# A change to a kernel

A Trainium2 kernel in raw Bass. Each change is traced through the code before it is run; then its result is given, and at the end why.

## The inputs

From the reference program:

~~~python
kernel_name = 'mk_lm_tower_d2_tok_ids512_r4_a0b03f'
~~~

The reference program's inputs, by name, type and shape:

~~~text
x: int32 [4, 512]
itok_BS_0_4999: int32 [4, 512]
fside_BS_numeric_value: float32 [4, 512]
mask_BS_i1_0: int32 [4, 512]
L0_tok_event_table: float32 [5000, 128]
L0_tok_value_table: float32 [1250, 128]
L0_tok_w1: float32 [1, 64]
L0_tok_b1: float32 [64]
L0_tok_w2: float32 [64, 128]
L0_tok_b2: float32 [128]
L0_attn_Wq: float32 [128, 128]
L0_attn_bq: float32 [128]
L0_attn_Wk: float32 [128, 128]
L0_attn_bk: float32 [128]
L0_attn_Wv: float32 [128, 128]
L0_attn_bv: float32 [128]
L0_attn_Wo: float32 [128, 128]
L0_attn_bo: float32 [128]
L0_ffn_Wq: float32 [128, 1024]
L0_ffn_bq: float32 [1024]
L0_ffn_keys: float32 [8, 2, 64, 64]
L0_ffn_w_down: float32 [4096, 128]
L0_ffn_w_up: float32 [4096, 128]
L1_attn_w_q: float32 [128, 512]
L1_attn_w_k: float32 [128, 512]
L1_attn_w_v: float32 [128, 512]
L1_attn_w_out: float32 [512, 128]
L1_attn_b_out: float32 [128]
L1_ffn_gate_weight: float32 [128, 16]
L1_ffn_w1: float32 [16, 128, 128]
L1_ffn_b1: float32 [16, 128]
L1_ffn_w2: float32 [16, 128, 128]
L1_ffn_b2: float32 [16, 128]
~~~

## The kernel

This version passes the check below. Parts that the changes do not touch are left out, as marked.

~~~python
import concourse.bass as bass
from concourse import mybir
from contextlib import ExitStack
def tower(nc, x_idx, val_idx, num_rows, mask_idx, event_table, value_table, tok_w1, tok_b1, tok_w2b2,
          a0_wqkv, a0_bqkv, a0_wo, a0_bo, pk_wqT, pk_bq, pk_keys, pk_down, pk_up,
          a1_wq, a1_wk, a1_wv, a1_wo, a1_bo, moe_gate, moe_w1, moe_b1, moe_w2, moe_b2, out):
    F32, F16, F32R = mybir.dt.float32, mybir.dt.float16, mybir.dt.float32r
    I32, U32, U16 = mybir.dt.int32, mybir.dt.uint32, mybir.dt.uint16
    ALU, ACT, AX = mybir.AluOpType, mybir.ActivationFunctionType, mybir.AxisListType
    ds = bass.ds
    P = 128
    B, S, D = 4, 512, 128
    TPB = S // P
    NT = B * TPB
    EPS = 1e-5
    HD = tok_w1.shape[0]
    H = 8
    UNITS = H * TPB
    DH0 = D // H
    AUG = 32
    HPG = P // AUG
    DH1 = 64
# ... lines 23 to 25 left out
    HALF = P // 2
# ... lines 27 to 29 left out
    P_UNIT = 1024.0
    NG = NV // 4
# ... lines 32 to 40 stand in the diff
            return ctx.enter_context(nc.sbuf_tensor(name, shape, dt))
        def sem(name):
            return ctx.enter_context(nc.semaphore(name))
        bank = [ctx.enter_context(nc.psum_tensor(f"bank{i}", [P, 512], F32))[:, :] for i in range(2)]
        quad = ctx.enter_context(nc.psum_tensor("quad", [P, 4, 512], F32))
        bank += [quad[:, i, :] for i in range(4)]
        bank += [ctx.enter_context(nc.psum_tensor(f"bank{i}", [P, 512], F32))[:, :] for i in (6, 7)]
        uvpT16 = bank[7].bitcast(F16)[:, 256:256 + 4 * P].rearrange("p (n t) -> p n t", n=4)
        h = sb("h", [P, NT * D])
        ident = sb("ident", [P, P])
        ones = sb("ones", [P, P])
        mhalf = sb("mhalf", [P, TPB * H])
        phalf = sb("phalf", [P, TPB * H])
        def h_tile(t):
            return h[:, ds(t * D, D)]
# ... lines 56 to 59 left out
        xn = sb("xn", [P, TPB, D])
        xnT = sb("xnT", [P, S])
        w2b2 = sb("w2b2", [HD + 1, D])
        bo0 = sb("bo0", [1, D])
        bo1 = sb("bo1", [1, D])
        gate_w = sb("gate_w", [P, NE])
        b1e = sb("b1e", [P, NE])
# ... lines 67 to 74 stand in the diff
        wu = wu_t[:].rearrange("p (v d) -> p v d", v=NV)
        class Scope:
            def __init__(self):
                self.stack = ExitStack()
            def sb(self, name, shape, dt=F32):
                return self.stack.enter_context(nc.sbuf_tensor(name, shape, dt))
            def close(self):
                self.stack.close()
        class AttentionMemory:
            def __init__(self, n, sc, k_parts):
                self.qT = sc.sb(n + "_qT", [P, H, S], F32R)
                self.kT = sc.sb(n + "_kT", [P, k_parts, H, S], F32R)
                self.v = sc.sb(n + "_v", [P, TPB, H, P], F32R)
                self.eT = sc.sb(n + "_eT", [P, 2, 2, TPB, S], F32R)
                self.e = sc.sb(n + "_e", [P, 3, S])
                self.en = sc.sb(n + "_en", [P, 3, S])
                self.negmax = sc.sb(n + "_negmax", [P, 4])
                self.rowsum = sc.sb(n + "_rowsum", [P, 4])
                self.rrec = sc.sb(n + "_rrec", [P, 4])
        num_b, tanhT = wd_t[0:HD, 0:B * S], wd_t[0:HD + 1, B * S:2 * B * S]
        ev_rows, vv_rows = wu_t[:, 0:NT * D], wu_t[:, NT * D:2 * NT * D]
        idx_e = sb("idx_e", [P, NT], I32)
        idx_v = sb("idx_v", [P, NT], I32)
        mask_i = sb("mask_i", [P, NT], I32)
        mask_f = sb("mask_f", [P, NT])
# ... lines 100 to 118 stand in the diff
        vals_t = sC.sb("vals", [P, NV * P])
        vals = vals_t[:].rearrange("p (v t) -> p v t", v=NV)
# ... lines 121 to 159 left out
        mD = AttentionMemory("a1", sD, 2)
        oT1 = sD.sb("oT1", [P, H, S])
# ... lines 162 to 176 left out
        affT = sE.sb("affT", [P, S])[:]
        work = sE.sb("work", [P, S])[:]
        gT = sE.sb("gT", [P, S])[:]
        gN = sE.sb("gN", [P, S])[:]
        top8 = sE.sb("top8", [P, 8])
# ... lines 182 to 188 stand in the diff
        tanh_done, emb_ps, h_ready = sem("tanh_done"), sem("emb_ps"), sem("h_ready")
        out_dma = sem("out_dma")
        class LN:
            def __init__(self, n):
# ... lines 193 to 195 left out
                self.ps = sem(n + "_xnT_in_psum")
                self.sb = sem(n + "_xnT_in_sbuf")
        lnB, lnC, lnD, lnE = LN("lnB"), LN("lnC"), LN("lnD"), LN("lnE")
        class ATT:
            def __init__(self, n, mem, oT, group, scale):
                self.mem, self.oT, self.group, self.scale = mem, oT, group, scale
                self.groups = H // group
                self.qk = sem(n + "_logits_in_psum")
                self.mx = sem(n + "_max_ready")
                self.ex = sem(n + "_exp_done")
                self.rc = sem(n + "_sum_inverted")
                self.nr = sem(n + "_exp_normalised")
                self.tr = sem(n + "_expT_in_psum")
                self.hi = sem(n + "_expT_hi")
                self.lo = sem(n + "_expT_lo")
                self.pv = sem(n + "_pv_done")
# ... lines 212 to 223 stand in the diff
        sc_ps, sc_sb, idx_rdy, i8e_rdy = sem("scores_in_psum"), sem("scores_in_sbuf"), sem("first_indices"), sem("indices_expanded")
        best, pexp, uvp_rdy = sem("best_ready"), sem("pexp"), sem("uvp_ready")
# ... lines 226 to 229 left out
        lg_ps, lg_exp_in, lg_exp, aff_rdy = sem("gate_in_psum"), sem("gate_exp_in"), sem("gate_exp"), sem("aff_ready")
        affT_ps, affT_sb, gT_rdy, gN_ps, gN_rdy = sem("affT_in_psum"), sem("affT_in_sbuf"), sem("gT_ready"), sem("gN_in_psum"), sem("gN_ready")
# ... lines 232 to 237 stand in the diff
            sp.dma_start(idx_e[:], x_idx).then_inc(ld_idx, 16)
            sp.dma_start(idx_v[:], val_idx).then_inc(ld_idx, 16)
            sp.dma_start(mask_i[:], mask_idx).then_inc(ld_tok, 16)
            sp.dma_start(num_b, num_rows.partition_broadcast(HD)).then_inc(ld_tok, 16)
# ... lines 242 to 255 stand in the diff
            sp.dma_start(wu_t[:], pk_up).then_inc(ld_exp, 16)
            sp.wait_ge(a0.add, B)
            sp.dma_start(vals_t[:, 0:1024], pk_wqT).then_inc(ld_pk, 16)
            sp.dma_start(vals_t[:, 1024:2048], pk_keys).then_inc(ld_pk, 16)
            sp.wait_ge(relu_rdy, NT * NV // IG)
            sp.dma_start(wq1, a1_wq).then_inc(ld_a1, 16)
            sp.dma_start(wk1, a1_wk).then_inc(ld_a1, 16)
            sp.dma_start(wv1, a1_wv).then_inc(ld_a1, 16)
            sp.wait_ge(ffn_add, NT)
            sp.dma_start(wo1[:], a1_wo.rearrange("p (h d) -> p h d", h=H)).then_inc(ld_wo1, 16)
            sp.dma_start(w1_flat, moe_w1).then_inc(ld_moe, 16)
            sp.dma_start(w2_flat, moe_w2).then_inc(ld_moe, 16)
            for n, b in enumerate((1, 2, 3, 0)):
                sp.wait_ge(seq_done, n + 1)
                sp.dma_start(out[b].rearrange("(j p) d -> p j d", p=P),
                             h[:, b * S:(b + 1) * S].rearrange("p (j d) -> p j d", j=TPB)).then_inc(out_dma, 16)
            sp.wait_ge(out_dma, 16 * B)
        @block.gpsimd
        def _(pool):
            nc.gpsimd.memset(ident[:], 0.0)
            nc.gpsimd.memset(ones[:], 1.0)
            nc.gpsimd.memset(mhalf[:], -0.5)
            nc.gpsimd.memset(phalf[:], 0.5)
# ... lines 279 to 293 stand in the diff
            def normalise(a, b):
                m = a.mem
                for s in range(UNITS):
                    pool.wait_ge(a.rc, b * UNITS + s + 1)
                    if s >= 3:
                        pool.wait_ge(a.tr, b * UNITS + s - 2)
# ... lines 300 to 318 stand in the diff
            nc.gpsimd.iota(iota8[:], [[1, TOP], [0, HK]], base=0, channel_multiplier=0,
                           allow_small_or_imprecise_dtypes=True)
            nc.gpsimd.tensor_copy(ident16[:], ident[:])
            nc.gpsimd.memset(psp[:], 0.0)
            nc.gpsimd.memset(ones_r[:].bitcast(F32), 1.0).then_inc(consts, 1)
            def weigh_second(t):
                for n, (c, k, slot) in enumerate(((0, 0, 2), (0, 1, 0), (1, 1, 1), (2, 1, 0), (3, 1, 1))):
# ... lines 326 to 342 left out
        def _(act):
            def copy_xnT(ln, i, n=S, src=None, dst=None):
                act.wait_ge(ln.ps, i + 1)
                nc.scalar.copy(xnT[:, 0:n] if dst is None else dst,
                               bank[7][:, 0:n]).then_inc(ln.sb, 1)
            def attention(a, b, next_ln=None):
                m = a.mem
                def exp(s):
# ... lines 351 to 353 left out
                    nc.scalar.activation(m.e[:, s % 3, :], bank[LOGITS[s % 3]][:, :], ACT.Exp,
                                         bias=m.negmax[:, s % 4:s % 4 + 1],
                                         accum_out=m.rowsum[:, s % 4:s % 4 + 1]).then_inc(a.ex, 1)
                def expT_hi(s):
                    hd, j = s // TPB, s % TPB
# ... lines 359 to 363 left out
                def outT(g):
                    act.wait_ge(a.pv, b * UNITS + TPB * a.group * (g + 1))
                    nc.scalar.copy(a.oT[:, g, :], bank[4 + g % 2]).then_inc(a.ots, 1)
                for s in range(UNITS + 9):
                    if s < UNITS:
                        exp(s)
                    if 0 <= s - 3 < UNITS:
# ... lines 371 to 374 left out
                    if s == UNITS + 4 and next_ln is not None:
                        copy_xnT(next_ln, b + 1)
            act.wait_ge(ld_tok, 80)
# ... lines 378 to 415 stand in the diff
            act.wait_ge(kb_zero, 1)
            for n in range(2):
                act.wait_ge(kw_ps, n + 3)
                nc.scalar.copy(keyb[0:1, n * 512:(n + 1) * 512], bank[2 + n][0:1, :]).then_inc(kw_sb, 1)
            def copy_xnT_tile(t):
                copy_xnT(lnC, t, P, dst=xnT_tile(t))
# ... lines 422 to 546 left out
        def _(dve):
            V = nc.vector
            def ln_stats(ln, first, n):
                for j in range(n):
                    V.bn_stats(stats[:, j, :], h_tile(first + j))
                dve.drain()
                for j in range(n):
                    V.bn_aggr(mv[:, j, :], stats[:, j, :])
                dve.drain()
                V.tensor_scalar(veps[:, 0:n], mv[:, 0:n, 1], EPS, None, ALU.add).then_inc(ln.var, 1)
            def ln_scale(ln, i, first, n):
                if ln is lnE and i:
                    dve.wait_ge(ln.ps, i)
                dve.wait_ge(ln.rstd, i + 1)
                for j in range(n):
                    last = V.tensor_scalar(xn[:, j, :], h_tile(first + j), mv[:, j, 0:1], rstd[:, j:j + 1],
                                           ALU.subtract, ALU.mult)
                last.then_inc(ln.xn, 1)
            def layer_norm(ln, i, first, n):
                ln_stats(ln, first, n)
                ln_scale(ln, i, first, n)
            def attention(a, b, next_ln=None):
                m = a.mem
                def rowmax(s):
                    dve.wait_ge(a.qk, b * UNITS + s + 1)
                    V.tensor_reduce(m.negmax[:, s % 4:s % 4 + 1], bank[LOGITS[s % 3]][:, :], AX.X, ALU.max,
                                    negate=True).then_inc(a.mx, 1)
# ... lines 574 to 578 left out
                def expT_lo(s):
                    hd, j = s // TPB, s % TPB
                    dve.wait_ge(a.hi, b * UNITS + s + 1)
                    part = m.eT[:, hd % 2, :, :, j * P:(j + 1) * P]
                    V.tensor_tensor(part[:, 1], bank[2 + s % 2].rearrange("p (c n) -> p c n", c=TPB),
                                    part[:, 0].bitcast(F32), ALU.subtract).then_inc(a.lo, 1)
                for s in range(UNITS + 4):
# ... lines 586 to 589 left out
                    if 0 <= s - 4 < UNITS:
                        expT_lo(s - 4)
                    if s == UNITS and next_ln is not None:
                        ln_stats(next_ln, (b + 1) * TPB, TPB)
                    if s == UNITS + 2 and next_ln is not None:
                        ln_scale(next_ln, b + 1, (b + 1) * TPB, TPB)
            def residual(a, b):
# ... lines 597 to 692 stand in the diff
            def half_max(t):
# ... lines 694 to 902 left out
        def _(pe):
            mm, tp = nc.tensor.matmul, nc.tensor.transpose
            def transpose_xn(ln, i, n=TPB):
                pe.wait_ge(ln.xn, i + 1)
                for j in range(n):
                    last = tp(bank[7][:, j * P:(j + 1) * P], xn[:, j, :], ident[:])
                last.then_inc(ln.ps, 1)
            def attention(a, b, logits, next_ln=None):
# ... lines 911 to 918 left out
                def pv(s):
                    hd, c = s // TPB, s % TPB
# ... lines 921 to 930 left out
                for s in range(UNITS + 8):
# ... lines 932 to 939 left out
                    if s == UNITS + 3 and next_ln is not None:
                        transpose_xn(next_ln, b + 1)
            def project(a, b, wo, bo):
                pe.wait_ge(a.ots, b * a.groups + a.groups)
                for j in range(TPB):
                    dst = bank[6][:, j * D:(j + 1) * D]
                    for g in range(a.groups):
# ... lines 947 to 997 stand in the diff
            for k, lhs in enumerate((wqT_s, bqb_s)):
                for q in range(2):
                    for n in range(H // 2):
                        hd = q * (H // 2) + n
                        last = mm(bank[2 * k + q][:, n * P:(n + 1) * P], lhs[:, hd, :], keys_s[:, hd, :],
# ... lines 1003 to 1006 left out
            pe.wait_ge(consts, 2)
            pe.wait_ge(ld_exp, 32)
            def scores(t, inner_done):
# ... lines 1010 to 1018 left out
                for q in range(2):
                    span = slice(q * 512, (q + 1) * 512)
# ... lines 1021 to 1173 left out
    P, H, NK = 128, 8, 64
# ... lines 1175 to 1222 left out
~~~

## The check

Each version is built for the chip and then run in the instruction-level simulator with its race detector on. The run must end, and the outputs must be finite and agree with the reference within bounds. A version can fail by a data race, a semaphore race, a deadlock, NaN or inf, wrong values, a read of memory that it has not written, or a refusal by the build. The simulator fills memory that was never written with NaN and refuses most reads of bytes that still belong to an earlier tile. The race detector takes semaphore waits and drains, with what follows from them, as order. Queue order serves between TensorE's matmuls and transposes, except in the row-tile case below; on another engine it does not order a compute instruction's write after an earlier compute instruction's read, whatever the distance. It also counts as data races, when nothing orders them, two engines on one PSUM bank and 32-partition quadrant, reads included; two matmuls from different row tiles of one tiling mode into one bank and quadrant; and two Pool instructions in which different Q7 cores both read or both write the same 16 partitions, the cores being counted from each operand's start partition. A wait on an engine's compute instruction covers its earlier compute instructions. Most reads of SBUF or PSUM bytes last written under another tensor's name are refused, padding included.

## Change 1, to the kernel above

~~~diff
--- before.py
+++ after.py
@@ -32,9 +32,11 @@
     IG = 4
     NE, CAP = 16, S // 16 * 2
     EP = 32
-    EMB = (0, 4, 5, 6)
     VD, VP = GP - 1, GP + 1
     LOGITS = (0, 1, 6)
+    NU0 = B * UNITS
+    PAIRS, SLOTS = H // 2, 6
+    VB = HPG * (P + AUG)
     GATED = 9
     with ExitStack() as ctx:
         def sb(name, shape, dt=F32):
@@ -67,8 +69,10 @@
         b2e = sb("b2e", [P, D])
         bq_s = sb("bq_s", [P, H])
         wo0 = sb("wo0", [P, H // HPG, D])
-        wqkv0 = sb("wqkv0", [P, 3 * D])
-        bqkv0 = sb("bqkv0", [P, 3 * D])
+        qkv_wb = sb("qkv_wb", [P, 2, 4 * D])
+        q_mean = sb("q_mean", [P, 2, H])
+        wqkv0, bqkv0 = qkv_wb[:, 0, :], qkv_wb[:, 1, :]
+        half_mask = sb("half_mask", [P, 1])
         wd_t = sb("wd", [P, NV * P])
         wu_t = sb("wu", [P, NV * D])
         wd = wd_t[:].rearrange("p (v u) -> p v u", v=NV)
@@ -100,19 +104,27 @@
         w1c = sb("w1c", [HD, 1])
         b1c = sb("b1c", [HD, 1])
         sB = Scope()
-        mB = AttentionMemory("a0", sB, 1)
+        qT0 = sB.sb("a0_qT", [P, SLOTS, S], F32R)
+        kT0 = sB.sb("a0_kT", [P, SLOTS, 2, S], F32R)
+        v0 = sB.sb("a0_v", [P, 2, TPB * H // HPG, VB], F32R)
+        eT0 = sB.sb("a0_eT", [P, 2, 2, TPB, S], F32R)
+        e0 = sB.sb("a0_e", [P, 3, S])
+        en0 = sB.sb("a0_en", [P, 3, S])
+        negmax0 = sB.sb("a0_negmax", [P, 4])
+        rowsum0 = sB.sb("a0_rowsum", [P, 4])
+        rrec0 = sB.sb("a0_rrec", [P, 4])
         oT0 = sB.sb("oT0", [P, H // HPG, S])
-        qkv0 = sB.sb("qkv0", [P, TPB, 3 * D])
-        q_aug = sB.sb("q_aug", [P, TPB * H, AUG])
-        k_aug = sB.sb("k_aug", [P, TPB * H, AUG])
-        q_st = sB.sb("q_st", [P, TPB * H, 4, AUG])
-        k_st = sB.sb("k_st", [P, TPB * H, 2, 2, AUG])
+        qkv0 = sB.sb("qkv0", [P, TPB, 4 * D])
+        q_aug = sB.sb("q_aug", [P, TPB, H, 2, AUG])
+        k_aug = sB.sb("k_aug", [P, TPB, H, 2, AUG])
+        sq0 = sB.sb("sq0", [P, 2, TPB, D])
         st0 = sB.sb("st0", [P, 12, TPB, H])
-        dev, dev2, k2, q2 = [q_st[:, :, n, 0:DH0].rearrange("p (j h) d -> p j h d", j=TPB) for n in range(4)]
-        q4 = qkv0[:, :, 0:D].rearrange("p j (h d) -> p j h d", h=H)
-        k4 = qkv0[:, :, D:2 * D].rearrange("p j (h d) -> p j h d", h=H)
-        qa = q_aug[:].rearrange("p (j h) a -> p j h a", j=TPB)
-        ka = k_aug[:].rearrange("p (j h) a -> p j h a", j=TPB)
+        dev2, k2 = [sq0[:, n].rearrange("p j (h d) -> p j h d", h=H) for n in range(2)]
+        q2 = k2
+        q4, k4, dev = [qkv0[:, :, n * D:(n + 1) * D].rearrange("p j (h d) -> p j h d", h=H) for n in (0, 1, 3)]
+        qa, ka = q_aug[:, :, :, 0, :], k_aug[:, :, :, 0, :]
+        def v0_diag(n, part):
+            return v0[:, n % 2].rearrange("p (j g) (a r) -> p j g a r", j=TPB, a=HPG)[:, :, :, :, part * DH0:(part + 1) * DH0]
         sB.close()
         sC = Scope()
         relu_in_t = sC.sb("relu_in", [P, 2, NV, P])
@@ -182,7 +194,7 @@
         hidT = sE.sb("hidT", [P, 2, S])
         y0 = sE.sb("y0", [P, NE, S])
         sE.close()
-        consts, v_zero = sem("consts_ready"), sem("v0_cleared")
+        consts = sem("consts_ready")
         ld_idx, ld_tok, ld_a0, ld_pk, ld_exp = sem("ld_idx"), sem("ld_tok"), sem("ld_a0"), sem("ld_pk"), sem("ld_exp")
         ld_a1, ld_moe = sem("ld_a1"), sem("ld_moe")
         gath = [sem(f"rows_gathered{b}") for b in range(B)]
@@ -212,12 +224,15 @@
                 self.ots = sem(n + "_outT_in_sbuf")
                 self.proj = sem(n + "_projected")
                 self.add = sem(n + "_h_added")
-        a0, a1 = ATT("a0", mB, oT0, HPG, 1.0), ATT("a1", mD, oT1, 1, DH1 ** -0.5)
+        a0, a1 = ATT("a0", None, oT0, HPG, 1.0), ATT("a1", mD, oT1, 1, DH1 ** -0.5)
+        v_zero0 = sem("v0_blocks_cleared")
         qkv_ps, qkv_sb = sem("qkv_in_psum"), sem("qkv_in_sbuf")
-        squares, dev_rdy, k_aug_rdy = sem("squares"), sem("q_centred"), sem("k_aug_ready")
-        sig2, sigma, nf, enf, aug = sem("q_var"), sem("q_sigma"), sem("q_nf"), sem("q_exp_nf"), sem("aug_ready")
-        st_hi, st_lo, v0_hi, v0_lo = sem("stack_hi"), sem("stack_lo"), sem("v0_hi"), sem("v0_lo")
-        augT_ps, augT_act, augT_dve = sem("augT_in_psum"), sem("augT_by_act"), sem("augT_by_dve")
+        wdev_rdy, ka_copied, sq_k, sq_dev, sq_q = (sem("centred_weights"), sem("k_copied"), sem("k_squares"),
+                                                  sem("dev_squares"), sem("q_squares"))
+        k_sum, k_dup, sig2, sigma = sem("k_aug_ready"), sem("k_aug_doubled"), sem("q_var"), sem("q_sigma")
+        nf, enf, q_rdy, q_dup = sem("q_nf"), sem("q_exp_nf"), sem("q_aug_ready"), sem("q_aug_doubled")
+        v0_hi, v0_lo = sem("v0_hi"), sem("v0_lo")
+        augT_ps, augT_hi, augT_lo = sem("augT_in_psum"), sem("augT_hi"), sem("augT_lo")
         p1_ps, p1_hi, p1_lo = sem("proj1_in_psum"), sem("proj1_hi"), sem("proj1_lo")
         bq_b, kw_ps, kw_sb, kb_lo = sem("bq_spread"), sem("keyw_in_psum"), sem("keyw_in_sbuf"), sem("keyb_lo")
         kb_zero = sem("keyb_cleared")
@@ -232,6 +247,10 @@
         hid_ps, hid_sb, y_ps, y_add, b2_ps = sem("hid_in_psum"), sem("hid_ready"), sem("y_in_psum"), sem("y_added"), sem("b2_in_psum")
         seq_done = sem("sequence_done")
         y0_sb, ld_wo1 = sem("y0_in_sbuf"), sem("ld_wo1")
+        def qkv_bank(n, j):
+            return 7 if n else j
+        def chunk_bank(n, u):
+            return (7, 7, 7, 7, 7, 4, 7, 4)[u] if n else (4, 5, 6, 7, 0, 1, 2, 3)[u]
         block = ctx.enter_context(nc.Block())
         @block.sync
         def _(sp):
@@ -242,14 +261,14 @@
             sp.dma_start(w1c[:], tok_w1).then_inc(ld_tok, 16)
             sp.dma_start(b1c[:], tok_b1).then_inc(ld_tok, 16)
             sp.dma_start(w2b2[:], tok_w2b2).then_inc(ld_tok, 16)
+            sp.dma_start(wqkv0[:, 0:3 * D], a0_wqkv).then_inc(ld_a0, 16)
+            sp.dma_start(bqkv0[:, 0:3 * D], a0_bqkv.partition_broadcast(P)).then_inc(ld_a0, 16)
             sp.dma_start(bo0[:], a0_bo).then_inc(ld_a0, 16)
             sp.dma_start(bo1[:], a1_bo).then_inc(ld_a1, 16)
             sp.dma_start(gate_w[:], moe_gate).then_inc(ld_moe, 16)
             sp.dma_start(b1e[:], moe_b1).then_inc(ld_moe, 16)
             sp.dma_start(bq_s[:], pk_bq).then_inc(ld_pk, 16)
             sp.dma_start(b2e[:], moe_b2).then_inc(ld_moe, 16)
-            sp.dma_start(wqkv0[:], a0_wqkv).then_inc(ld_a0, 16)
-            sp.dma_start(bqkv0[:], a0_bqkv.partition_broadcast(P)).then_inc(ld_a0, 16)
             sp.dma_start(wo0[:], a0_wo.rearrange("p (g d) -> p g d", g=H // HPG)).then_inc(ld_a0, 16)
             sp.wait_ge(h_ready, B)
             sp.dma_start(wd_t[:], pk_down).then_inc(ld_exp, 16)
@@ -279,15 +298,18 @@
             pool.drain()
             nc.gpsimd.affine_select(out=ident[:], in_=ident[:], compare_op=ALU.not_equal, fill=1.0, base=0,
                                     pattern=[[-1, P]], channel_multiplier=1).then_inc(consts, 1)
-            def gather(b):
-                for t in range(b * TPB, (b + 1) * TPB):
-                    for rows, idx, table in ((ev_rows, idx_e, event_table), (vv_rows, idx_v, value_table)):
-                        nc.gpsimd.indirect_dma_start(
-                            out=rows[:, t * D:(t + 1) * D], out_offset=None, in_=table,
-                            in_offset=bass.IndirectOffsetOnAxis(ap=idx[:, t:t + 1].bitcast(U32), axis=0)).then_inc(gath[b], 16)
+            def gather_rows(t, rows, idx, table):
+                nc.gpsimd.indirect_dma_start(
+                    out=rows[:, t * D:(t + 1) * D], out_offset=None, in_=table,
+                    in_offset=bass.IndirectOffsetOnAxis(ap=idx[:, t:t + 1].bitcast(U32), axis=0)).then_inc(gath[t // TPB], 16)
+            def gather_event(t):
+                gather_rows(t, ev_rows, idx_e, event_table)
+            def gather_value(t):
+                gather_rows(t, vv_rows, idx_v, value_table)
             pool.wait_ge(ld_idx, 32)
-            gather(0)
-            gather(1)
+            for t in range(TPB):
+                gather_event(t)
+                gather_value(t)
             def rstd_step(ln, i, n):
                 pool.wait_ge(ln.var, i + 1)
                 nc.gpsimd.tensor_tensor(rstd[:, 0:n], veps[:, 0:n], mhalf[:, 0:n], ALU.pow).then_inc(ln.rstd, 1)
@@ -300,19 +322,44 @@
                     nc.gpsimd.tensor_tensor(m.en[:, s % 3, :], m.e[:, s % 3, :],
                                             m.rrec[:, s % 4:s % 4 + 1].to_broadcast([P, S]),
                                             ALU.mult).then_inc(a.nr, 1)
-            def powers0(b):
-                rstd_step(lnB, b, TPB)
-                if isinstance(b, int) and b == 0:
-                    gather(2)
-                    gather(3)
-                pool.wait_ge(sig2, b + 1)
-                nc.gpsimd.tensor_tensor(st0[:, 2], st0[:, 1], phalf[:].rearrange("p (j h) -> p j h", j=TPB),
-                                        ALU.pow).then_inc(sigma, 1)
-            powers0(0)
-            with pool.Fori(0, B - 1) as b:
-                normalise(a0, b)
-                powers0(b + 1)
-            normalise(a0, B - 1)
+            def heads0_pool(n, L):
+                if L == 4:
+                    rstd_step(lnB, n, TPB)
+                if L == 17:
+                    pool.wait_ge(k_sum, n + 1)
+                    pool.wait_ge(ka_copied, n + 1)
+                    nc.gpsimd.tensor_copy(k_aug[:, :, :, 1, 0:DH0 + 2], k_aug[:, :, :, 0, 0:DH0 + 2]).then_inc(k_dup, 1)
+                if 18 <= L < 18 + TPB:
+                    j = L - 18
+                    if j == 0:
+                        pool.wait_ge(sig2, n + 1)
+                    nc.gpsimd.tensor_tensor(st0[:, 2, j], st0[:, 1, j], phalf[:, 0:H], ALU.pow).then_inc(sigma, 1)
+                if n == 0 and 20 <= L < 24:
+                    gather_event(TPB + L - 20)
+                if L == 25:
+                    pool.wait_ge(q_rdy, n + 1)
+                    nc.gpsimd.tensor_copy(q_aug[:, :, :, 1, 0:DH0 + 2], q_aug[:, :, :, 0, 0:DH0 + 2]).then_inc(q_dup, 1)
+                if n == 0 and 26 <= L < 30:
+                    gather_value(TPB + L - 26)
+            def normalise0(s):
+                pool.wait_ge(a0.rc, s + 1)
+                if s >= 3:
+                    pool.wait_ge(a0.tr, s - 2)
+                nc.gpsimd.tensor_tensor(en0[:, s % 3, :], e0[:, s % 3, :], rrec0[:, s % 4:s % 4 + 1].to_broadcast([P, S]),
+                                        ALU.mult).then_inc(a0.nr, 1)
+            for L in range(32):
+                heads0_pool(0, L)
+            for s in range(NU0):
+                normalise0(s)
+                b, L = s // UNITS, s % UNITS
+                if b + 1 < B:
+                    heads0_pool(b + 1, L)
+                if b + 2 < B and L >= 16:
+                    t = (b + 2) * TPB + (L - 16) // 4
+                    if L % 4 == 0:
+                        gather_event(t)
+                    if L % 4 == 2:
+                        gather_value(t)
             pool.wait_ge(a0.add, B)
             nc.gpsimd.iota(iota_u[:], [[1, NU], [0, 2]], base=0, channel_multiplier=0,
                            allow_small_or_imprecise_dtypes=True)
@@ -378,38 +425,70 @@
             for b in range(B):
                 nc.scalar.activation(tanhT[0:HD, b * S:(b + 1) * S], num_b[:, b * S:(b + 1) * S], ACT.Tanh,
                                      bias=b1c[:, 0:1], scale=w1c[:, 0:1]).then_inc(tanh_done, 1)
-            def heads0(b):
-                act.wait_ge(qkv_sb, b * TPB + TPB)
-                nc.scalar.square(k2, k4).then_inc(squares, 1)
-                nc.scalar.copy(ka[:, :, :, 0:DH0], k4)
-                act.wait_ge(dev_rdy, b + 1)
-                nc.scalar.square(dev2, dev).then_inc(squares, 1)
-                nc.scalar.square(q2, q4).then_inc(squares, 1)
-                act.drain()
-                act.wait_ge(k_aug_rdy, b + 1)
-                nc.scalar.copy(k_st[:, :, :, 0, :].bitcast(F32R), k_aug[:].unsqueeze(2).to_broadcast([P, TPB * H, 2, AUG])).then_inc(st_hi, 1)
-                act.wait_ge(v_zero, 1)
-                for a in range(HPG):
-                    last = nc.scalar.copy(mB.v[:, :, a:H:HPG, a * AUG:a * AUG + DH0],
-                                          qkv0[:, :, 2 * D:].rearrange("p j (g a d) -> p j g a d", a=HPG, d=DH0)[:, :, :, a, :])
-                last.then_inc(v0_hi, 1)
-                for n in range(H):
-                    act.wait_ge(augT_ps, b * 2 * H + n + 1)
-                    nc.scalar.copy(mB.kT[:, 0, n, :], bank[n % 4][:, :]).then_inc(augT_act, 1)
-                    if n == 3:
-                        act.wait_ge(nf, b + 1)
-                        nc.scalar.activation(st0[:, 6], st0[:, 5], ACT.Exp, scale=-1.0).then_inc(enf, 1)
-                act.wait_ge(aug, b + 1)
-                nc.scalar.copy(q_st[:, :, 0:2, :].bitcast(F32R), q_aug[:].unsqueeze(2).to_broadcast([P, TPB * H, 2, AUG])).then_inc(st_hi, 1)
-                for n in range(0, H, 2):
-                    act.wait_ge(augT_ps, b * 2 * H + H + n + 1)
-                    nc.scalar.copy(mB.qT[:, n, :], bank[n % 4][:, :]).then_inc(augT_act, 1)
-            copy_xnT(lnB, 0)
-            heads0(0)
-            with act.Fori(0, B - 1) as b:
-                attention(a0, b, lnB)
-                heads0(b + 1)
-            attention(a0, B - 1)
+            def heads0_act(n, L):
+                if L == 8:
+                    if n:
+                        act.wait_ge(qkv_ps, n * TPB)
+                    copy_xnT(lnB, n)
+                if L == 17:
+                    act.wait_ge(qkv_sb, (n + 1) * TPB)
+                    if n:
+                        act.wait_ge(augT_ps, n * 2 * PAIRS)
+                    nc.scalar.copy(ka[:, :, :, 0:DH0], k4).then_inc(ka_copied, 1)
+                    nc.scalar.square(k2, k4).then_inc(sq_k, 1)
+                    nc.scalar.square(dev2, dev).then_inc(sq_dev, 1)
+                if L == 19:
+                    act.wait_ge(k_sum, n + 1)
+                    nc.scalar.square(q2, q4).then_inc(sq_q, 1)
+                if L == 18:
+                    act.wait_ge(v_zero0, 1)
+                    if n >= 2:
+                        act.wait_ge(a0.pv, (n - 1) * UNITS)
+                    for j in range(TPB):
+                        last = nc.scalar.copy(v0_diag(n, 0)[:, j],
+                                              qkv0[:, j, 2 * D:3 * D].rearrange("p (g a d) -> p g a d", a=HPG, d=DH0))
+                    last.then_inc(v0_hi, 1)
+                if L == 24:
+                    act.wait_ge(nf, n + 1)
+                    nc.scalar.activation(st0[:, 6], st0[:, 5], ACT.Exp, scale=-1.0).then_inc(enf, 1)
+                for u, at in enumerate((20, 22, 24, 26, 28, 29, 30, 31)):
+                    if L == at:
+                        c = n * PAIRS + u % PAIRS
+                        act.wait_ge(augT_ps, n * 2 * PAIRS + u + 1)
+                        if c >= SLOTS:
+                            act.wait_ge(a0.qk, 8 * (c - SLOTS + 1))
+                        dst = kT0[:, c % SLOTS, 0, :] if u < PAIRS else qT0[:, c % SLOTS, :]
+                        nc.scalar.copy(dst, bank[chunk_bank(n, u)][:, :]).then_inc(augT_hi, 1)
+            def exp0(s):
+                act.wait_ge(a0.mx, s + 1)
+                if s >= 3:
+                    act.wait_ge(a0.nr, s - 2)
+                nc.scalar.activation(e0[:, s % 3, :], bank[LOGITS[s % 3]][:, :], ACT.Exp, bias=negmax0[:, s % 4:s % 4 + 1],
+                                     accum_out=rowsum0[:, s % 4:s % 4 + 1]).then_inc(a0.ex, 1)
+            def expT_hi0(s):
+                hd, j = s // TPB, s % TPB
+                act.wait_ge(a0.tr, s + 1)
+                if j == 0 and hd >= 2:
+                    act.wait_ge(a0.pv, TPB * (hd - 1))
+                nc.scalar.copy(eT0[:, hd % 2, 0, :, j * P:(j + 1) * P],
+                               bank[2 + s % 2].rearrange("p (c n) -> p c n", c=TPB)).then_inc(a0.hi, 1)
+            def outT0(g):
+                act.wait_ge(a0.pv, TPB * HPG * (g + 1))
+                if g >= 2:
+                    act.wait_ge(a0.proj, (g - 2) // 2 + 1)
+                nc.scalar.copy(oT0[:, g % 2, :], bank[4 + g % 2]).then_inc(a0.ots, 1)
+            for L in range(32):
+                heads0_act(0, L)
+            for s in range(NU0 + 9):
+                if s < NU0:
+                    exp0(s)
+                if 0 <= s - 3 < NU0:
+                    expT_hi0(s - 3)
+                if s - 8 > 0 and (s - 8) % (TPB * HPG) == 0:
+                    outT0((s - 8) // (TPB * HPG) - 1)
+                b, L = s // UNITS, s % UNITS
+                if b + 1 < B:
+                    heads0_act(b + 1, L)
             for n in range(2):
                 act.wait_ge(kw_ps, n + 1)
                 nc.scalar.copy(keyw[:, n * 512:(n + 1) * 512], bank[n][:, :]).then_inc(kw_sb, 1)
@@ -597,96 +676,141 @@
                 dve.wait_ge(a.proj, b + 1)
                 V.tensor_tensor(h[:, ds(b * S, S)], h[:, ds(b * S, S)], bank[6], ALU.add).then_inc(a.add, 1)
             V.memset(tanhT[HD:HD + 1, :], 1.0).then_inc(tanh_done, 1)
+            dve.wait_ge(ld_tok, 80)
+            V.tensor_copy(mask_f[:], mask_i[:])
             V.memset(q_aug[:], 0.0)
             V.memset(k_aug[:], 0.0)
-            V.memset(mB.v[:].bitcast(F32), 0.0).then_inc(v_zero, 1)
+            V.memset(half_mask[:], 0.0)
             dve.drain()
             V.memset(ka[:, :, :, DH0 + 1:DH0 + 2], 1.0)
-            dve.wait_ge(ld_tok, 80)
-            V.tensor_copy(mask_f[:], mask_i[:])
+            for q in (1, 3):
+                V.memset(half_mask[q * AUG:(q + 1) * AUG, :], -1.0)
+            dve.wait_ge(ld_a0, 32)
+            q_cols = qkv_wb[:, :, 0:D].rearrange("p w (h d) -> p w h d", h=H)
+            V.tensor_reduce(q_mean[:], q_cols, AX.X, ALU.add)
             dve.drain()
+            V.tensor_scalar(q_mean[:], q_mean[:], 1.0 / DH0, None, ALU.mult)
+            dve.drain()
+            V.tensor_tensor(qkv_wb[:, :, 3 * D:4 * D].rearrange("p w (h d) -> p w h d", h=H), q_cols,
+                            q_mean[:].unsqueeze(3).to_broadcast([P, 2, H, DH0]), ALU.subtract).then_inc(wdev_rdy, 1)
+            V.memset(v0[:].bitcast(F32), 0.0).then_inc(v_zero0, 1)
             def embed(b):
                 span = slice(b * S, (b + 1) * S)
-                dve.wait_ge(emb_ps, b + 1)
-                V.tensor_tensor(h[:, span].rearrange("p (j d) -> p j d", j=TPB),
-                                bank[EMB[b]][:, :].rearrange("p (j d) -> p j d", j=TPB),
-                                mask_f[:, b * TPB:(b + 1) * TPB].unsqueeze(2).to_broadcast([P, TPB, D]), ALU.mult)
                 dve.wait_ge(gath[b], 16 * 2 * TPB)
                 V.tensor_tensor(ev_rows[:, span], ev_rows[:, span], vv_rows[:, span], ALU.add)
                 dve.drain()
-                V.tensor_tensor(h[:, span], h[:, span], ev_rows[:, span], ALU.add).then_inc(h_ready, 1)
-                dve.drain()
-            def heads0(b, before=None):
+                dve.wait_ge(emb_ps, b + 1)
+                for j in range(TPB):
+                    t = b * TPB + j
+                    last = V.scalar_tensor_tensor(h_tile(t), bank[7][:, j * D:(j + 1) * D], mask_f[:, t:t + 1],
+                                                  ev_rows[:, t * D:(t + 1) * D], ALU.mult, ALU.add)
+                last.then_inc(h_ready, 1)
+                dve.drain()
+            def heads0_dve(n, L):
                 def wide(s):
                     return st0[:, s].unsqueeze(3).to_broadcast([P, TPB, H, DH0])
+                if L == 3:
+                    embed(n)
+                if L == 4:
+                    ln_stats(lnB, n * TPB, TPB)
+                if L == 6:
+                    if n:
+                        dve.wait_ge(lnB.ps, n)
+                    ln_scale(lnB, n, n * TPB, TPB)
                 for j in range(TPB):
-                    dve.wait_ge(qkv_ps, b * TPB + j + 1)
-                    V.tensor_tensor(qkv0[:, j, :], bank[j][:, 0:3 * D], bqkv0[:], ALU.add).then_inc(qkv_sb, 1)
-                if before is not None:
-                    residual(a0, before)
-                else:
-                    embed(1)
-                dve.drain()
-                V.tensor_reduce(st0[:, 0], q4, AX.X, ALU.add)
-                dve.drain()
-                V.tensor_scalar(st0[:, 0], st0[:, 0], 1.0 / DH0, None, ALU.mult)
-                dve.wait_ge(squares, 3 * b + 1)
-                V.tensor_reduce(ka[:, :, :, DH0], k2, AX.X, ALU.add).then_inc(k_aug_rdy, 1)
-                dve.drain()
-                V.tensor_tensor(dev, q4, wide(0), ALU.subtract).then_inc(dev_rdy, 1)
-                dve.drain()
-                V.tensor_reduce(st0[:, 3], dev, AX.X, ALU.add, apply_absolute_value=True)
-                dve.wait_ge(squares, 3 * b + 2)
-                V.tensor_reduce(st0[:, 1], dev2, AX.X, ALU.add)
-                dve.drain()
-                V.tensor_scalar(st0[:, 1], st0[:, 1], 1.0 / DH0, EPS, ALU.mult, ALU.add).then_inc(sig2, 1)
-                dve.wait_ge(squares, 3 * b + 3)
-                V.tensor_reduce(st0[:, 8], q2, AX.X, ALU.add)
-                dve.wait_ge(st_hi, 2 * b + 1)
-                V.tensor_tensor(k_st[:, :, :, 1, :].bitcast(F32R), k_aug[:].unsqueeze(2).to_broadcast([P, TPB * H, 2, AUG]),
-                                k_st[:, :, :, 0, :], ALU.subtract).then_inc(st_lo, 1)
-                dve.wait_ge(v0_hi, b + 1)
-                for a in range(HPG):
-                    lo = a * AUG + DH0
-                    last = V.tensor_tensor(mB.v[:, :, a:H:HPG, lo:lo + DH0],
-                                           qkv0[:, :, 2 * D:].rearrange("p j (g a d) -> p j g a d", a=HPG, d=DH0)[:, :, :, a, :],
-                                           mB.v[:, :, a:H:HPG, lo - DH0:lo].bitcast(F32), ALU.subtract)
-                last.then_inc(v0_lo, 1)
-                if before is None:
-                    embed(2)
-                    embed(3)
-                dve.wait_ge(sigma, b + 1)
-                V.tensor_scalar(st0[:, 4], st0[:, 2], EPS, None, ALU.add)
-                dve.drain()
-                V.reciprocal(st0[:, 4], st0[:, 4])
-                dve.drain()
-                V.tensor_tensor(st0[:, 5], st0[:, 3], st0[:, 4], ALU.mult).then_inc(nf, 1)
-                dve.wait_ge(enf, b + 1)
-                V.tensor_scalar(st0[:, 7], st0[:, 6], 1.0, None, ALU.add)
-                dve.drain()
-                V.reciprocal(st0[:, 7], st0[:, 7])
-                dve.drain()
-                V.tensor_scalar(st0[:, 10], st0[:, 7], 2.0, DH0 ** -0.5, ALU.mult, ALU.add)
-                V.tensor_scalar(qa[:, :, :, DH0], st0[:, 7], -1.0, None, ALU.mult)
-                dve.drain()
-                V.tensor_tensor(qa[:, :, :, DH0 + 1], qa[:, :, :, DH0], st0[:, 8], ALU.mult)
-                V.tensor_tensor(qa[:, :, :, 0:DH0], q4, wide(10), ALU.mult)
-                dve.drain()
-                V.engine_nop().then_inc(aug, 1)
-                dve.wait_ge(st_hi, 2 * b + 2)
-                V.tensor_tensor(q_st[:, :, 2:4, :].bitcast(F32R), q_aug[:].unsqueeze(2).to_broadcast([P, TPB * H, 2, AUG]),
-                                q_st[:, :, 0:2, :], ALU.subtract).then_inc(st_lo, 1)
-                for n in range(1, H, 2):
-                    dve.wait_ge(augT_ps, b * 2 * H + H + n + 1)
-                    V.tensor_copy(mB.qT[:, n, :], bank[n % 4][:, :]).then_inc(augT_dve, 1)
-            embed(0)
-            layer_norm(lnB, 0, 0, TPB)
-            heads0(0)
-            with dve.Fori(0, B - 1) as b:
-                attention(a0, b, lnB)
-                heads0(b + 1, b)
-            attention(a0, B - 1)
-            residual(a0, B - 1)
+                    if L == 10 + 2 * j:
+                        dve.wait_ge(qkv_ps, n * TPB + j + 1)
+                        if n and j == 0:
+                            dve.wait_ge(v0_hi, n)
+                        V.tensor_tensor(qkv0[:, j, :], bank[qkv_bank(n, j)][:, :], bqkv0, ALU.add).then_inc(qkv_sb, 1)
+                if L == 17:
+                    dve.drain()
+                    V.tensor_reduce(st0[:, 3], dev, AX.X, ALU.add, apply_absolute_value=True)
+                if L == 18:
+                    dve.wait_ge(sq_k, n + 1)
+                    if n:
+                        dve.wait_ge(augT_ps, n * 2 * PAIRS)
+                    V.tensor_reduce(ka[:, :, :, DH0], k2, AX.X, ALU.add).then_inc(k_sum, 1)
+                if L == 19:
+                    dve.wait_ge(sq_dev, n + 1)
+                    V.tensor_reduce(st0[:, 1], dev2, AX.X, ALU.add)
+                    dve.drain()
+                    V.tensor_scalar(st0[:, 1], st0[:, 1], 1.0 / DH0, EPS, ALU.mult, ALU.add).then_inc(sig2, 1)
+                if L == 20:
+                    dve.wait_ge(sq_q, n + 1)
+                    V.tensor_reduce(st0[:, 8], q2, AX.X, ALU.add)
+                    dve.wait_ge(v0_hi, n + 1)
+                    for j in range(TPB):
+                        last = V.tensor_tensor(v0_diag(n, 1)[:, j], qkv0[:, j, 2 * D:3 * D].rearrange("p (g a d) -> p g a d", a=HPG, d=DH0),
+                                               v0_diag(n, 0)[:, j].bitcast(F32), ALU.subtract)
+                    last.then_inc(v0_lo, 1)
+                if L == 24:
+                    dve.wait_ge(sigma, (n + 1) * TPB)
+                    V.tensor_scalar(st0[:, 4], st0[:, 2], EPS, None, ALU.add)
+                    dve.drain()
+                    V.reciprocal(st0[:, 4], st0[:, 4])
+                    dve.drain()
+                    V.tensor_tensor(st0[:, 5], st0[:, 3], st0[:, 4], ALU.mult).then_inc(nf, 1)
+                if L == 25:
+                    dve.wait_ge(enf, n + 1)
+                    V.tensor_scalar(st0[:, 7], st0[:, 6], 1.0, None, ALU.add)
+                    dve.drain()
+                    V.reciprocal(st0[:, 7], st0[:, 7])
+                    dve.drain()
+                    V.tensor_scalar(st0[:, 10], st0[:, 7], 2.0, DH0 ** -0.5, ALU.mult, ALU.add)
+                    V.tensor_scalar(qa[:, :, :, DH0], st0[:, 7], -1.0, None, ALU.mult)
+                    dve.drain()
+                    V.tensor_tensor(qa[:, :, :, DH0 + 1], qa[:, :, :, DH0], st0[:, 8], ALU.mult)
+                    V.tensor_tensor(qa[:, :, :, 0:DH0], q4, wide(10), ALU.mult)
+                    dve.drain()
+                    V.engine_nop().then_inc(q_rdy, 1)
+                for u, at in enumerate((21, 23, 25, 27, 29, 30, 31, 32)):
+                    if L == at:
+                        c = n * PAIRS + u % PAIRS
+                        dve.wait_ge(augT_hi, n * 2 * PAIRS + u + 1)
+                        src = bank[chunk_bank(n, u)][:, :]
+                        if u < PAIRS:
+                            V.tensor_tensor(kT0[:, c % SLOTS, 1, :], src, kT0[:, c % SLOTS, 0, :].bitcast(F32),
+                                            ALU.subtract).then_inc(augT_lo, 1)
+                        else:
+                            part = qT0[:, c % SLOTS, :]
+                            V.scalar_tensor_tensor(part, part.bitcast(F32), half_mask[:, 0:1], src,
+                                                   ALU.mult, ALU.add).then_inc(augT_lo, 1)
+            def rowmax0(s):
+                dve.wait_ge(a0.qk, s + 1)
+                V.tensor_reduce(negmax0[:, s % 4:s % 4 + 1], bank[LOGITS[s % 3]][:, :], AX.X, ALU.max,
+                                negate=True).then_inc(a0.mx, 1)
+            def invert0(s):
+                dve.wait_ge(a0.ex, s + 1)
+                if s >= 4:
+                    dve.wait_ge(a0.nr, s - 3)
+                V.reciprocal(rrec0[:, s % 4:s % 4 + 1], rowsum0[:, s % 4:s % 4 + 1]).then_inc(a0.rc, 1)
+            def expT_lo0(s):
+                hd, j = s // TPB, s % TPB
+                dve.wait_ge(a0.hi, s + 1)
+                part = eT0[:, hd % 2, :, :, j * P:(j + 1) * P]
+                V.tensor_tensor(part[:, 1], bank[2 + s % 2].rearrange("p (c n) -> p c n", c=TPB),
+                                part[:, 0].bitcast(F32), ALU.subtract).then_inc(a0.lo, 1)
+            def residual0(b):
+                dve.wait_ge(a0.proj, b + 1)
+                V.tensor_tensor(h[:, b * S:(b + 1) * S], h[:, b * S:(b + 1) * S], bank[5], ALU.add).then_inc(a0.add, 1)
+            for L in range(33):
+                heads0_dve(0, L)
+            for s in range(NU0 + 4):
+                if s < NU0:
+                    rowmax0(s)
+                if 0 <= s - 1 < NU0:
+                    invert0(s - 1)
+                if 0 <= s - 4 < NU0:
+                    expT_lo0(s - 4)
+                b, L = s // UNITS, s % UNITS
+                if L == 0 and 0 < b < B:
+                    heads0_dve(b, 32)
+                if b + 1 < B:
+                    heads0_dve(b + 1, L)
+                if L == 13 and b:
+                    residual0(b - 1)
+            residual0(B - 1)
             dve.drain()
             dve.wait_ge(ld_pk, 48)
             V.tensor_copy(bqb_s, bq_s[:].unsqueeze(2).to_broadcast([P, H, P])).then_inc(bq_b, 1)
@@ -947,51 +1071,109 @@
                         mm(dst, a.oT[:, g, j * P:(j + 1) * P], wo(g), start=(g == 0), stop=False)
                     last = mm(dst, ones[0:1, :], bo, start=False, stop=True)
                 last.then_inc(a.proj, 1)
+            def logits0(s):
+                hd, j = s % UNITS // TPB, s % TPB
+                c, rows = s // UNITS * PAIRS + hd // 2, slice(hd % 2 * (P // 2), (hd % 2 + 1) * (P // 2))
+                if s % (2 * TPB) == 0:
+                    pe.wait_ge(augT_lo, s // UNITS * 2 * PAIRS + PAIRS + hd // 2 + 1)
+                if s >= 3:
+                    pe.wait_ge(a0.ex, s - 2)
+                for part in range(2):
+                    last = mm(bank[LOGITS[s % 3]][:, :], qT0[rows, c % SLOTS, j * P:(j + 1) * P], kT0[rows, c % SLOTS, part, :],
+                              start=(part == 0), stop=(part == 1))
+                last.then_inc(a0.qk, 1)
+            def expT0(s):
+                pe.wait_ge(a0.nr, s + 1)
+                if s >= 2:
+                    pe.wait_ge(a0.lo, s - 1)
+                for c in range(TPB):
+                    last = tp(bank[2 + s % 2][:, c * P:(c + 1) * P], en0[:, s % 3, c * P:(c + 1) * P], ident[:])
+                last.then_inc(a0.tr, 1)
+            def pv0(s):
+                hd, c = s // TPB, s % TPB
+                g, a = hd // HPG, hd % HPG
+                b = s // UNITS
+                if c == 0:
+                    pe.wait_ge(a0.lo, TPB * (hd + 1))
+                if s % UNITS == 0:
+                    pe.wait_ge(v0_lo, b + 1)
+                    if b:
+                        pe.wait_ge(augT_lo, (b + 1) * 2 * PAIRS)
+                if s % UNITS == UNITS // 2 and b:
+                    pe.wait_ge(a0.add, b)
+                if s % (TPB * HPG) == 0 and g >= 2:
+                    pe.wait_ge(a0.ots, g - 1)
+                for part in range(2):
+                    last = mm(bank[4 + g % 2], v0[:, b % 2, c * 2 + g % 2, a * P:(a + 1) * P], eT0[:, hd % 2, part, c, :],
+                              start=(a == 0 and c == 0 and part == 0),
+                              stop=(a == HPG - 1 and c == TPB - 1 and part == 1))
+                last.then_inc(a0.pv, 1)
+            def project0(b):
+                pe.wait_ge(a0.ots, 2 * (b + 1))
+                for j in range(TPB):
+                    dst = bank[5][:, j * D:(j + 1) * D]
+                    for g in range(2):
+                        mm(dst, oT0[:, g, j * P:(j + 1) * P], wo0[:, g, :], start=(g == 0), stop=False)
+                    last = mm(dst, ones[0:1, :], bo0[:], start=False, stop=True)
+                last.then_inc(a0.proj, 1)
+            def heads0_pe(n, L):
+                if L == 2:
+                    if n:
+                        pe.wait_ge(augT_lo, n * 2 * PAIRS - 1)
+                    for j in range(TPB):
+                        last = mm(bank[7][:, j * D:(j + 1) * D], tanhT[:, n * S + j * P:n * S + (j + 1) * P], w2b2[:],
+                                  start=True, stop=True)
+                    last.then_inc(emb_ps, 1)
+                if L == 8:
+                    if n == 0:
+                        pe.wait_ge(consts, 1)
+                    pe.wait_ge(h_ready, n + 1)
+                    transpose_xn(lnB, n)
+                for j in range(TPB):
+                    if L == 10 + 2 * j:
+                        if j == 0:
+                            pe.wait_ge(lnB.sb, n + 1)
+                            if n == 0:
+                                pe.wait_ge(wdev_rdy, 1)
+                                pe.wait_ge(ld_a0, 64)
+                        elif n:
+                            pe.wait_ge(qkv_sb, n * TPB + j)
+                        mm(bank[qkv_bank(n, j)][:, :], xnT[:, j * P:(j + 1) * P], wqkv0, start=True, stop=True).then_inc(qkv_ps, 1)
+                for u, at in enumerate((21, 23, 25, 27, 29, 30, 31, 32)):
+                    if L == at:
+                        if u == 0:
+                            pe.wait_ge(k_dup, n + 1)
+                            pe.wait_ge(qkv_sb, (n + 1) * TPB)
+                        if u == PAIRS:
+                            pe.wait_ge(q_dup, n + 1)
+                        if n and u:
+                            pe.wait_ge(augT_lo, n * 2 * PAIRS + (u if u <= PAIRS else u - 1))
+                        if n and chunk_bank(n, u) == 4:
+                            pe.wait_ge(a0.ots, 2 * (n - 1) + 1)
+                        src = k_aug if u < PAIRS else q_aug
+                        for j in range(TPB):
+                            last = tp(bank[chunk_bank(n, u)][:, j * P:(j + 1) * P],
+                                      src[:, j, u % PAIRS * 2:u % PAIRS * 2 + 2].rearrange("p h r a -> p (h r a)"), ident[:])
+                        last.then_inc(augT_ps, 1)
             pe.wait_ge(ld_tok, 80)
             pe.wait_ge(tanh_done, B + 1)
-            for b in range(B):
-                for j in range(TPB):
-                    last = mm(bank[EMB[b]][:, j * D:(j + 1) * D], tanhT[:, b * S + j * P:b * S + (j + 1) * P], w2b2[:],
-                              start=True, stop=True)
-                last.then_inc(emb_ps, 1)
-            pe.wait_ge(consts, 1)
-            pe.wait_ge(ld_a0, 64)
-            def logits0(s):
-                hd, j = s // TPB, s % TPB
-                mm(bank[LOGITS[s % 3]][:, :], mB.qT[:, hd, j * P:(j + 1) * P], mB.kT[:, 0, hd, :],
-                   start=True, stop=True).then_inc(a0.qk, 1)
-            def project0(b):
-                project(a0, b, lambda g: wo0[:, g, :], bo0[:])
-            def heads0(b, before=None):
-                pe.wait_ge(lnB.sb, b + 1)
-                for j in range(TPB):
-                    mm(bank[j][:, 0:3 * D], xnT[:, j * P:(j + 1) * P], wqkv0[:], start=True, stop=True).then_inc(qkv_ps, 1)
-                if before is not None:
-                    project0(before)
-                pe.wait_ge(qkv_sb, b * TPB + TPB)
-                for n in range(2 * H):
-                    if n % H == 0:
-                        pe.wait_ge(st_lo, 2 * b + n // H + 1)
-                    if n >= 4:
-                        if n - 4 < H or n % 2 == 0:
-                            pe.wait_ge(augT_act, b * 12 + (n - 3 if n - 4 < H else H + (n - 4 - H) // 2 + 1))
-                        else:
-                            pe.wait_ge(augT_dve, b * 4 + (n - 4 - H) // 2 + 1)
-                    for j in range(TPB):
-                        row = j * H + n % H
-                        src = q_st[:, row, :, :].rearrange("p q a -> p (q a)") if n >= H else \
-                            k_st[:, row, :, :, :].rearrange("p q r a -> p (q r a)")
-                        last = tp(bank[n % 4][:, j * P:(j + 1) * P], src, ident[:])
-                    last.then_inc(augT_ps, 1)
-                pe.wait_ge(v0_lo, b + 1)
-                pe.wait_ge(augT_act, b * 12 + 12)
-                pe.wait_ge(augT_dve, b * 4 + 4)
-            transpose_xn(lnB, 0)
-            heads0(0)
-            with pe.Fori(0, B - 1) as b:
-                attention(a0, b, logits0, lnB)
-                heads0(b + 1, b)
-            attention(a0, B - 1, logits0)
+            for L in range(33):
+                heads0_pe(0, L)
+            pe.wait_ge(augT_lo, 2 * PAIRS)
+            for s in range(NU0 + 8):
+                if s < NU0:
+                    logits0(s)
+                if 0 <= s - 3 < NU0:
+                    expT0(s - 3)
+                if s >= 8:
+                    pv0(s - 8)
+                b, L = s // UNITS, s % UNITS
+                if L == 0 and 0 < b < B:
+                    heads0_pe(b, 32)
+                if b + 1 < B:
+                    heads0_pe(b + 1, L)
+                if L == 12 and b:
+                    project0(b - 1)
             project0(B - 1)
             pe.wait_ge(bq_b, 1)
             pe.wait_ge(ld_pk, 48)
~~~

### Trace

1. The diff, hunk by hunk.
 - Constants: EMB goes; NU0=128, PAIRS=4, SLOTS=6, VB=640 arrive.
 - Weights: qkv_wb [P,2,512] replaces wqkv0 and bqkv0, with q_mean and half_mask added.
 - Scope sB: ring-slotted qT0/kT0, doubled v0, wider qkv0, doubled q_aug/k_aug, sq0.
 - Semaphores: per-stage names replace stacks; qkv_bank and chunk_bank are defined.
 - SP: wqkv0 and bqkv0 loads move ahead of bo0, all on ld_a0.
 - Pool: gathers split by row, heads0_pool and normalise0 unrolled.
 - ACT: heads0_act, exp0, expT_hi0, outT0.
 - DVE: start-up centring of the weights, heads0_dve, the attention steps, residual0 on bank 5.
 - PE: logits0 with K=64, expT0, pv0, project0, heads0_pe, for n >= 1 on banks 7 and 4.

2. Space. sB in bytes: qT0 12288, kT0 24576, v0 2·8·640·4=40960, eT0 32768, e0 and en0 12288, small ones 48, oT0 4096, qkv0 8192, q_aug and k_aug 16384, sq0 4096, st0 1536: 157232. The views tanhT and vv_rows reach column 4096 of wd_t and wu_t; taking NV=32, those are 32768 together. The printed persistent tensors come to about 54080 with them. The sum is near 211312 against about 208 KiB. Lines 56 to 59 are left out, so the total cannot be fully formed; no excess is visible.

3. Is the hi/lo split of the logits right? A transposed pair has rows h, r, a: 2·2·32 = 128. Head 1 sits on rows 64 to 127, and `rows` selects 64 of them. half_mask is 0 on rows 0-31 and 64-95 and -1 on 32-63 and 96-127, so `part*mask + src` leaves rounded q in copy 0 and q minus hi in copy 1. kT0 holds hi in both copies for part 0 and lo for part 1. The four products sum to q·k. The pad columns 18 to 31 are zero from the memsets.

4. Row tiles: heads alternate between rows 0-63 and 64-127 while the banks rotate 0, 1, 6. s=3 writes bank 0 from head 0; s=6 writes bank 0 from head 1. Before s=6, `pe.wait_ge(a0.ex, s - 2)` asks for 4, so exp0(3) has run and its matmuls have finished. s=4 waits for ex 2, which covers s=1 on bank 1. Different row tiles never overlap in one bank.

5. Bank 7 for n=1: emb at L=2 waits augT_lo 7, which covers u=3 of n=0, the last bank 7 chunk. For n=2 the wait is 15, covering u=6 of n=1, also bank 7; u=7 uses bank 4. Then h_ready orders the DVE read of bank 7 before the xn transposes, lnB.sb orders the ACT copy before qkv j=0, and `qkv_sb >= n*TPB + j` orders each later j. For u=0 qkv_sb is waited to (n+1)·4. This chain holds.

6. Bank 4: u=5 waits `a0.ots >= 2*(n-1)+1`, so group 0 of sequence n-1 has been copied out; pv0's group 0 of the next sequence waits `augT_lo >= (b+1)*8`, so u=7 has been read. Bank 5 holds project0, and pv0 at its half sequence waits `a0.add >= b` before reusing it. Both are closed.

7. Slots: c=6 at n=1, u=2 waits a0.qk 8·(6-6+1)=8, the end of pair 0 (two heads of four units). c=15 waits 80, the end of pair 9. v0 at n=2 waits a0.pv 32, the end of sequence 0, on the same half. The reuse is covered.

8. Gathers: gath[b] receives eight DMAs, 128 in all, and embed waits 16·2·4 = 128. ev_rows lies in wu_t, whose load waits h_ready 4; tanhT is likewise finished by then. Full counts are asked for here.

9. The moved weight loads. SP issues, with no wait among them:
 `sp.dma_start(wqkv0[:, 0:3 * D], a0_wqkv).then_inc(ld_a0, 16)`
 `sp.dma_start(bqkv0[:, 0:3 * D], ...).then_inc(ld_a0, 16)`
 `sp.dma_start(bo0[:], a0_bo).then_inc(ld_a0, 16)`
 and later wo0, also +16 on ld_a0, still before `sp.wait_ge(h_ready, B)`. The total is 64. The old kernel waited only for `ld_a0, 64` on PE, which every increment must meet, and DVE's bias read followed through qkv_ps.
 Now DVE issues `dve.wait_ge(ld_a0, 32)` and then reduces q_cols of both halves of qkv_wb. Can something other than the first two loads make 32?

10. Test of that question. The Trainium skill page "DMA: Bandwidth & Descriptors" states that completion is not FIFO per issuing engine, and that when DMAs in flight share a semaphore, a later one's early engine completions can fill the count of an earlier one. bo0 is a [1, D] row, a small transfer; its 16 with 16 of wqkv0 gives 32 while bqkv0 is still landing. Partial counts from wo0 can do the same. No line makes SP hold bo0 or wo0 until DVE has passed its wait: SP's next wait, h_ready, comes after all four. DVE's earlier `ld_tok, 80` says nothing about ld_a0.

11. Does another line rescue it? PE's `ld_a0, 64` stands after wdev_rdy and orders the matmuls and, through qkv_ps, DVE's bias read. The DVE reduce and the centring subtract have only the 32. The other printed waits on shared load semaphores ask for whole totals (ld_tok 80, ld_pk 48, ld_exp 32, ld_idx 32), so 32 of 64 is a new kind of wait in this kernel. It can be met by different sets of increments, and the read of qkv_wb behind it has no certain producer.

12. Operands elsewhere: Pool touches SBUF only; F32R outputs are read through bitcast(F32) by DVE; DVE takes one PSUM input per instruction; the two inputs of an instruction start on the same partition; the half_mask memsets start on 32 and 96 after a drain.

13. Weighing. The bank and slot protocols traced hold. The remaining fault is the wait for 32 on ld_a0 with four unordered DMAs of 16 outstanding. It does not depend on a rare value schedule: the ambiguity is in the program and is reached at start-up. It should be reported as a semaphore wait that different increments can meet; the unordered read of qkv_wb is the same fault seen as data, ranked second.

Verdict before the run: it fails with a semaphore race (chance of passing: 9 in 100).

### Result

The version failed with a semaphore race.

~~~text
SemaphoreRace: DVE (I-3470) waits for semaphore $103 ld_a0 >= 32, which can be met by SP (I-59) (incremented it to 16), SP (I-60) (incremented it to 32) and also by SP (I-61) (incremented it to 48), SP (I-67) (incremented it to 64): on hardware the wait may pass after either.
~~~

## Trying a fix

Steps 9 to 11 found this: I-59 and I-60 are likely the `wqkv0` and `bqkv0` loads, I-61 and I-67 those of `bo0` and `wo0`. The first pair needs its own semaphore; waiting for 64 on DVE would tie centring to `wo0`.

~~~diff
--- before.py
+++ after.py
@@ -226,5 +226,5 @@
                 self.add = sem(n + "_h_added")
         a0, a1 = ATT("a0", None, oT0, HPG, 1.0), ATT("a1", mD, oT1, 1, DH1 ** -0.5)
-        v_zero0 = sem("v0_blocks_cleared")
+        v_zero0, ld_qkv = sem("v0_blocks_cleared"), sem("ld_qkv")
         qkv_ps, qkv_sb = sem("qkv_in_psum"), sem("qkv_in_sbuf")
         wdev_rdy, ka_copied, sq_k, sq_dev, sq_q = (sem("centred_weights"), sem("k_copied"), sem("k_squares"),
@@ -262,6 +262,6 @@
             sp.dma_start(b1c[:], tok_b1).then_inc(ld_tok, 16)
             sp.dma_start(w2b2[:], tok_w2b2).then_inc(ld_tok, 16)
-            sp.dma_start(wqkv0[:, 0:3 * D], a0_wqkv).then_inc(ld_a0, 16)
-            sp.dma_start(bqkv0[:, 0:3 * D], a0_bqkv.partition_broadcast(P)).then_inc(ld_a0, 16)
+            sp.dma_start(wqkv0[:, 0:3 * D], a0_wqkv).then_inc(ld_qkv, 16)
+            sp.dma_start(bqkv0[:, 0:3 * D], a0_bqkv.partition_broadcast(P)).then_inc(ld_qkv, 16)
             sp.dma_start(bo0[:], a0_bo).then_inc(ld_a0, 16)
             sp.dma_start(bo1[:], a1_bo).then_inc(ld_a1, 16)
@@ -686,5 +686,5 @@
             for q in (1, 3):
                 V.memset(half_mask[q * AUG:(q + 1) * AUG, :], -1.0)
-            dve.wait_ge(ld_a0, 32)
+            dve.wait_ge(ld_qkv, 32)
             q_cols = qkv_wb[:, :, 0:D].rearrange("p w (h d) -> p w h d", h=H)
             V.tensor_reduce(q_mean[:], q_cols, AX.X, ALU.add)
@@ -1136,5 +1136,5 @@
                             if n == 0:
                                 pe.wait_ge(wdev_rdy, 1)
-                                pe.wait_ge(ld_a0, 64)
+                                pe.wait_ge(ld_a0, 32)
                         elif n:
                             pe.wait_ge(qkv_sb, n * TPB + j)
~~~

Each wait for 32 now asks for the whole total of its semaphore: two loads on `ld_qkv`, and `bo0` with `wo0` on `ld_a0`. PE still reaches the weights through `wdev_rdy`, which follows the DVE wait. A left-out wait for 64 on `ld_a0` would hang, though none is printed. One more semaphore is small. The larger risk is a second fault in the long rewrite, in a bank or slot hand-over, though those traced hold. Chance of passing: 77 in 100.

The patched version passed the check.

The pass confirms that DVE's wait on `ld_qkv` can be met by the two weight loads alone, and that no left-out wait still needs 64 on `ld_a0`; the patched version was not run on a chip. The patch cures the fault: each printed wait on `ld_qkv` and `ld_a0` now asks for the whole total of its semaphore. It gives up only one more semaphore and keeps the early centring, and no other printed load wait shows the slip. PE's lowered count was not tested alone.

## Why change 1 failed

The deciding rule is in the message: a wait for a count must not be one that different increments can meet. The Trainium skill's page "DMA: Bandwidth & Descriptors" supports it with the rule that step 10 applies. Before the change the only printed wait on `ld_a0` was PE's, for the whole total, and DVE's bias read came after it through `qkv_ps`. By that page a chip could centre weights that have not landed (not run).

The trace in hindsight. The verdict before the run was right. Steps 9 and 10 decided it and hold, and step 11 found no line that rescues the read. The whole-total waits recount: `ld_tok` 5 x 16 = 80, `ld_pk` 48, `ld_exp` 32, `ld_idx` 32, and each gather semaphore 8 x 16 = 128. Step 2 could not form the space total because lines 56 to 59 are left out; the patched version's pass shows that the space fits, and that the bank, slot and row-tile orders of steps 4 to 7 satisfy the simulator. The unordered read that step 13 ranks second is the same fault, and the patched version does not have it.

To carry over. When a change adds an earlier wait for part of a DMA semaphore's total, list every DMA that increments it and can be in flight then. Unless only the wanted loads can make the count, the wait does not name them.
